# A change to a kernel

A Trainium2 kernel in raw Bass. Each change is traced through the code before it is run; then its result is given, and at the end why.

## The inputs

From the reference program:

~~~python
kernel_name = 'mk_gps_d1_gnn_r8_7035f7'
~~~

The reference program's inputs, by name, type and shape:

~~~text
x: float32 [6250, 256]
src: int32 [100000]
dst: int32 [100000]
edge_type_8: int32 [100000]
L0_gnn_bases: float32 [2, 30, 256, 256]
L0_gnn_coeffs: float32 [2, 8, 30]
L0_gnn_self_loops: float32 [2, 256, 256]
L0_mix_wq: float32 [256, 256]
L0_mix_bq: float32 [256]
L0_mix_wk: float32 [256, 256]
L0_mix_bk: float32 [256]
L0_mix_wv: float32 [256, 256]
L0_mix_bv: float32 [256]
L0_mix_wo: float32 [256, 256]
L0_mix_bo: float32 [256]
L0_ffn_router_w: float32 [32, 256]
L0_ffn_router_b: float32 [32]
L0_ffn_W1: float32 [32, 256, 64]
L0_ffn_b1: float32 [32, 64]
L0_ffn_W2: float32 [32, 64, 256]
L0_ffn_b2: float32 [32, 256]
~~~

## The kernel

This version passes the check below. Parts that the changes do not touch are left out, as marked.

~~~python
from contextlib import ExitStack
import numpy as np
import concourse.bass as bass
from concourse import mybir
F32 = mybir.dt.float32
F32R = mybir.dt.float32r
BF16 = mybir.dt.bfloat16
I32 = mybir.dt.int32
ALU = mybir.AluOpType
ACT = mybir.ActivationFunctionType
AX = mybir.AxisListType
ds = bass.ds
P = 128
N, D = 6250, 256
NB = -(-N // P)
NP = NB * P
LAST = N - (NB - 1) * P
H2 = D // P
NE = 100000
NT = -(-NE // P)
R = 8
NBASE = 30
TPG = 4
NG = -(-NT // TPG)
NTP = NG * TPG
RG = 16
FREE = 2
HALF = 2
ROW = D + 4
SKIP = 1 << 20
XS, XG = 16, 4
WARM = 116
HD = 32
E, HID = 32, 64
MAXT = (NP + E * (P - 1)) // P
EPS = 1e-5
PAD_DST = 8 * N
assert MAXT % XS == 0
def take(eng, sem, n=1):
    eng.wait_ge(sem, n)
    eng.sem_inc(sem, -n)
SEEN = {}
def reach(eng, sem, n=1):
    SEEN[sem.name] = SEEN.get(sem.name, 0) + n
    eng.wait_ge(sem, SEEN[sem.name])
class Scope:
    def __init__(self, nc, ctx, tag):
        self.nc, self.ctx, self.tag = nc, ctx, tag
    def sb(self, name, shape, dt=F32):
        return self.ctx.enter_context(self.nc.sbuf_tensor(f"{self.tag}_{name}", shape, dt))
    def ps(self, name, shape, dt=F32):
        return self.ctx.enter_context(self.nc.psum_tensor(f"{self.tag}_{name}", shape, dt))
    def sem(self, name):
        return self.nc.alloc_semaphore(f"{self.tag}_{name}")
class Shared:
    def __init__(self, nc, ctx):
        s = Scope(nc, ctx, "g")
        self.xT = s.sb("xT", [P, H2, NP])
        self.dst = s.sb("dst", [P, NTP])
        self.idx = s.sb("idx", [P, NTP], I32)
        self.bound = s.sb("bound", [1, P], I32)
        self.reuse = s.sb("reuse", [1, NG - RG], I32)
        self.iota = s.sb("iota", [P, P])
        self.ident = s.sb("ident", [P, P])
        self.zero = s.sb("zero", [P, P], BF16)
        self.blockno = s.sb("blockno", [P, NB + 1])
        self.dinv = s.sb("dinv", [P, NB])
        self.nodei = s.sb("nodei", [P, NB], I32)
        self.one = s.sb("one", [P, P], BF16)
        self.notri = s.sb("notri", [P, P], BF16)
        self.kvn = s.sb("kvn", [P, H2, P + P // HD])
        self.dve_own, self.scattered = s.sem("dve_own"), s.sem("scattered")
        self.agg_sems = {n: s.sem(n) for n in ("groups_in", "gate", "ring_ok", "agg_ok", "agg_free",
                                               *(f"oh_ok{h}" for h in range(HALF)), *(f"oh_free{h}" for h in range(HALF)))}
        dram = lambda name, shape, dt: nc.dram_tensor(name, shape, dt).ap()
        self.table = [dram(f"table{l}", (NP * R, D), F32) for l in range(2)]
        self.x1T = dram("x1T", (NP, D), F32)
        self.wrel = dram("wrel", (2 * 4 * R, D * D // 4), F32)
        self.bounds = dram("bounds", (P,), I32)
        self.bucket = dram("bucket", (MAXT * P, ROW), F32)
def by_input(ap):
    return ap.rearrange("r (p o) -> p r o", p=D // 4)
def load_weights(eng, g, wr, l, sem, lo=0, hi=D // 4):
    for q in range(4):
        at, p = (l * 4 + q) * R, q % 2 * (P // 2)
        eng.dma_start(wr[p + lo:p + hi, q // 2, :].rearrange("p (r o) -> p r o", r=R),
                      by_input(g.wrel[at:at + R, :])[lo:hi, :, :]).then_inc(sem, 16)
WEIGHTS_IN = 16 * 4
def table_rows(g, l, b):
    return g.table[l][ds(b * (P * R), P * R), :].rearrange("(p r) d -> p (r d)", r=R)
def startup(nc, g, a):
    G = 7
    NCH = NB // G
    PIECE = 2048
    NPC = D * D // 4 // PIECE
    NW = 2 * NPC
    BUF = 3
    AHEAD = 6
    CH = [(lo, lo + 512) for lo in range(0, R * D, 512)]
    NC = len(CH)
    NPAIR = (NB + 1) // 2
    with ExitStack() as ctx:
        s = Scope(nc, ctx, "pre")
        xs = s.sb("xs", [P, NB, D])
        st = s.sb("st", [P, G, 6])
        mv = s.sb("mv", [P, 2, G, 2])
        sd = s.sb("sd", [P, 2, 2, G])
        eps = s.sb("eps", [P, 1])
        edge = xs[:, 0:2 * G, :].rearrange("p b d -> p (b d)").bitcast(I32)
        dsti, eti, srci, dl = (edge[:, k * NTP:(k + 1) * NTP] for k in range(4))
        before = s.sb("before", [P, NG - 1])
# ... lines 112 to 119 left out
        idi = s.sb("idi", [P, P], I32)
        cf = s.sb("cf", [4 * NBASE, 2, 4 * R])
        bs = s.sb("bs", [4 * NBASE, BUF, PIECE])
        wst = s.sb("wst", [4 * R, 2, PIECE])
        rows = s.sb("rows", [P, 2, R * D])
        high = s.sb("high", [P, 2, H2, P], F32R)
        low = s.sb("low", [P, 2, H2, P], F32R)
        whigh = s.sb("whigh", [P, H2, R * D], F32R)
        wlow = s.sb("wlow", [P, H2, R * D], F32R)
        psum = s.ps("psum", [P, 8, 512])
        pT = psum[:, 4:6, :].rearrange("p k (j n) -> p (k j) n", j=2)
        x_in = [s.sem(f"x_in{c}") for c in range(NCH)]
        x_pad, io, const_ok, e_in = (s.sem(n) for n in ("x_pad", "io", "const_ok", "e_in"))
        var_ok, std_ok, xn_ok, xT_ps, xT_ok = (s.sem(n) for n in ("var_ok", "std_ok", "xn_ok", "xT_ps", "xT_ok"))
        bi_ok, bi_out, bound_in = (s.sem(n) for n in ("bi_ok", "bi_out", "bound_in"))
        cf_zero, cf_in, w_ps, w_sb = (s.sem(n) for n in ("cf_zero", "cf_in", "w_ps", "w_sb"))
        wr_in = [s.sem(f"wr_in{k}") for k in range(2)]
        bs_in = [s.sem(f"bs_in{k}") for k in range(BUF)]
        w_out = [s.sem(f"w_out{k}") for k in range(2)]
        whigh_ok, wlow_ok, high_ok, low_ok, chunk_ok, chunk_free = (s.sem(n) for n in (
            "whigh_ok", "wlow_ok", "high_ok", "low_ok", "chunk_ok", "chunk_free"))
        stored = [s.sem(f"stored{k}") for k in range(2)]
        dve_own = g.dve_own
        bases = [a["L0_gnn_bases"][l].rearrange("b (q i) o -> q b (i o)", q=4) for l in range(2)]
        block = ctx.enter_context(nc.Block())
        def piece_after(b):
            return NPC + b if NPC + b < NW else None
        @block.sync
        def _(eng):
            def rows_in(c):
                full = G if c < NCH - 1 else G - 1
                eng.dma_start(xs[:, c * G:c * G + full, :],
                              a["x"][c * G * P:(c * G + full) * P, :].rearrange("(b p) d -> p b d", p=P)).then_inc(x_in[c], 16)
            def load(n):
                l, c = divmod(n, NPC)
                if n >= BUF:
                    eng.wait_ge(w_ps, 4 * (n - BUF + 1))
                for q in range(4):
                    eng.dma_start(bs[q * NBASE:(q + 1) * NBASE, n % BUF, :],
                                  bases[l][q, :, c * PIECE:(c + 1) * PIECE]).then_inc(bs_in[n % BUF], 16)
            for n in range(NPC):
                load(n)
            rows_in(0)
            rows_in(1)
            for j, (lo, hi) in enumerate(((0, NPC - 1), (NPC - 1, NPC))):
                for k in range(2):
                    eng.wait_ge(w_out[k], 16 * ((hi + 1 - k) // 2))
                load_weights(eng, g, rows, 0, wr_in[j], lo * PIECE // D, hi * PIECE // D)
            for n in range(NPC, NPC + BUF):
                rows_in(n - NPC + 2)
                load(n)
            for c in range(2 + BUF, NCH):
                rows_in(c)
            eng.wait_ge(x_pad, 1)
            eng.dma_start(xs[0:LAST, NB - 1, :], a["x"][(NB - 1) * P:N, :]).then_inc(x_in[NCH - 1], 16)
            for n in range(NPC + BUF, NW):
                load(n)
        @block.gpsimd
        def _(eng):
            eng.memset(cf[:, :, :], 0.0).then_inc(cf_zero, 1)
            eng.memset(xs[:, NB - 1, :], 0.0).then_inc(x_pad, 1)
            eng.iota(idi[:, :], [[-1, P]], base=0, channel_multiplier=1).then_inc(io, 1)
            eng.iota(iti[:, :], [[1, P]], base=0, channel_multiplier=0).then_inc(io, 1)
            eng.iota(bni[:, :], [[P, NB + 1]], base=0, channel_multiplier=0).then_inc(io, 1)
            eng.iota(b128i[:, :], [[1, 1]], base=0, channel_multiplier=P).then_inc(io, 1)
            eng.iota(uio[:, :], [[1, NG - RG]], base=2, channel_multiplier=0).then_inc(io, 1)
            eng.iota(g.nodei[:, :], [[P, NB]], base=0, channel_multiplier=1).then_inc(io, 1)
            eng.memset(g.one[:, :], -1.0).then_inc(io, 1)
            eng.wait_ge(io, 7)
            nc.gpsimd.affine_select(out=g.notri[:, :], in_=g.one[:, :], compare_op=ALU.is_ge, fill=0.0, base=0,
                                    pattern=[[-1, P]], channel_multiplier=1).then_inc(io, 1)
            eng.wait_ge(xT_ps, G)
            eng.dma_start(dsti[:, :], a["dst"]).then_inc(e_in, 16)
            eng.dma_start(eti[:, :], a["edge_type_8"]).then_inc(e_in, 16)
            eng.dma_start(srci[:, :], a["src"]).then_inc(e_in, 16)
            eng.dma_start(dl[:, :], a["dst"][P - 1:P, :].to_broadcast([P, NTP])).then_inc(e_in, 16)
            eng.wait_ge(bi_ok, 1)
            eng.dma_start(g.bounds.rearrange("(p c) -> p c", c=1), bi[:, :]).then_inc(bi_out, 16)
            eng.wait_ge(bi_out, 16)
            eng.dma_start(g.bound[:, :], g.bounds.rearrange("(a w) -> a w", a=1)).then_inc(bound_in, 16)
            eng.wait_ge(bound_in, 16)
        @block.vector
        def _(eng):
            V = nc.vector
            def seq(ins):
                ins.then_inc(dve_own, 1)
                reach(eng, dve_own)
            def stats(c):
                eng.wait_ge(x_in[c], 16 if c < NCH - 1 else 32)
                for j in range(G):
                    ins = V.bn_stats(st[:, j, :], xs[:, c * G + j, :])
                seq(ins)
                for j in range(G):
                    ins = V.bn_aggr(mv[:, c % 2, j, :], st[:, j, :])
                ins.then_inc(var_ok, 1)
            def norm(c):
                eng.wait_ge(std_ok, c + 1)
                seq(V.reciprocal(sd[:, c % 2, 1, :], sd[:, c % 2, 0, :]))
                for j in range(G):
                    ins = V.tensor_scalar(xs[:, c * G + j, :], xs[:, c * G + j, :], mv[:, c % 2, j, 0:1],
                                          sd[:, c % 2, 1, j:j + 1], ALU.subtract, ALU.mult)
                ins.then_inc(xn_ok, 1)
            def low_part(b):
                eng.wait_ge(high_ok, b + 1)
                if b >= 2:
                    eng.wait_ge(chunk_ok, NC * (b - 1))
                V.tensor_tensor(low[:, b % 2, :, :], g.xT[:, :, b * P:(b + 1) * P], high[:, b % 2, :, :],
                                ALU.subtract).then_inc(low_ok, 1)
            def edges():
                eng.wait_ge(e_in, 64)
                V.tensor_copy(g.dst[:, :], dsti[:, :])
                V.scalar_tensor_tensor(out=g.idx[:, :], in0=srci[:, :], scalar=float(R), in1=eti[:, :],
                                       op0=ALU.mult, op1=ALU.add)
                last = dl[:, TPG - 1:(NG - 1) * TPG:TPG]
                seq(V.tensor_scalar(before[:, :], last, b128[:, 0:1], None, ALU.is_lt))
                seq(V.tensor_reduce(bf[:, :], before[:, :], AX.X, ALU.add))
                V.tensor_copy(bi[:, :], bf[:, :]).then_inc(bi_ok, 1)
                seq(V.tensor_scalar(ush[:, :], dl[0:1, TPG - 1:(NG - RG) * TPG:TPG], 7, None, ALU.logical_shift_right))
                seq(V.tensor_tensor(g.reuse[:, :], ush[:, :], uio[:, :], ALU.add))
            V.memset(eps[:, :], EPS)
            eng.wait_ge(io, 5)
            V.tensor_scalar(g.ident[:, :], idi[:, :], 0.0, None, ALU.is_equal).then_inc(const_ok, 1)
            eng.wait_ge(io, 8)
            V.memset(g.one[:, :], 1.0)
            V.memset(g.zero[:, :], 0.0)
            V.tensor_copy(g.iota[:, :], iti[:, :])
            V.tensor_copy(g.blockno[:, :], bni[:, :])
            seq(V.tensor_copy(b128[:, :], b128i[:, :]))
            stats(0)
            norm(0)
            stats(1)
            for n, (lo, hi) in enumerate(CH):
                eng.wait_ge(whigh_ok, n + 1)
                V.tensor_tensor(wlow[:, :, lo:hi], rows[:, :, lo:hi], whigh[:, :, lo:hi], ALU.subtract).then_inc(wlow_ok, 1)
                if n == 0:
                    low_part(0)
            norm(1)
            for b in range(1, NB):
                low_part(b)
                c, late = divmod(b - 1, 2)
                if c + 2 < NCH:
                    norm(c + 2) if late else stats(c + 2)
                elif c + 2 == NCH and not late:
                    edges()
        @block.tensor
        def _(eng):
            def turn(b):
                if b % G == 0:
                    eng.wait_ge(xn_ok, b // G + 1)
                if b >= 4 and b % 2 == 0:
                    eng.wait_ge(xT_ok, b // 2 - 1)
                for h in range(H2):
                    mm = nc.tensor.transpose(pT[:, b % 4, h * P:(h + 1) * P], xs[:, b, h * P:(h + 1) * P],
                                             g.ident[:, :])
                if b % 2 or b == NB - 1:
                    mm.then_inc(xT_ps, 1)
            def weights(n):
                eng.wait_ge(bs_in[n % BUF], 64 * (n // BUF + 1))
                for q in range(4):
                    i = 4 * n + q
                    if i >= 2:
                        eng.wait_ge(w_sb, i - 1)
                    nc.tensor.matmul(psum[0:4 * R, 6 + i % 2, :], cf[:, n // NPC, :], bs[:, n % BUF, q * 512:(q + 1) * 512],
                                     start=True, stop=True).then_inc(w_ps, 1)
            def multiply(b):
                eng.wait_ge(low_ok, b + 1)
                x, w = (high[:, b % 2, :, :], low[:, b % 2, :, :]), (whigh, wlow)
                for n, (lo, hi) in enumerate(CH):
                    if b == 0:
                        eng.wait_ge(wlow_ok, n + 1)
                    else:
                        eng.wait_ge(chunk_free, NC * (b - 1) + n + 1)
                    for h in range(H2):
                        for i, j in ((0, 0), (0, 1), (1, 0)):
                            mm = nc.tensor.matmul(psum[:, n, 0:hi - lo], x[i][:, h, :], w[j][:, h, lo:hi],
                                                  start=(h == i + j == 0), stop=(h == H2 - 1 and i == 1))
                    mm.then_inc(chunk_ok, 1)
            eng.wait_ge(const_ok, 1)
            eng.wait_ge(cf_in, 128)
            for n in range(NPC):
                weights(n)
            for b in range(AHEAD):
                turn(b)
            for b in range(NB):
                multiply(b)
                if piece_after(b) is not None:
                    weights(piece_after(b))
                if b + AHEAD < NB:
                    turn(b + AHEAD)
        @block.scalar
        def _(eng):
            def root(c):
                eng.wait_ge(var_ok, c + 1)
                nc.scalar.activation(sd[:, c % 2, 0, :], mv[:, c % 2, :, 1], ACT.Sqrt, bias=eps[:, :]).then_inc(std_ok, 1)
            def turned(b):
                n = min(2, NB - b)
                eng.wait_ge(xT_ps, b // 2 + 1)
                nc.scalar.copy(g.xT[:, :, b * P:(b + n) * P].rearrange("p h (k n) -> p k h n", k=n),
                               pT[:, b % 4:b % 4 + n, :].rearrange("p k (h n) -> p k h n", h=H2)).then_inc(xT_ok, 1)
            def weights(n):
                if n >= 2:
                    eng.wait_ge(w_out[n % 2], 16 * (n // 2))
                for q in range(4):
                    i = 4 * n + q
                    eng.wait_ge(w_ps, i + 1)
                    nc.scalar.copy(wst[:, n % 2, q * 512:(q + 1) * 512], psum[0:4 * R, 6 + i % 2, :]).then_inc(w_sb, 1)
                eng.wait_ge(w_sb, 4 * n + 4)
                l, c = divmod(n, NPC)
                eng.dma_start(g.wrel[l * 4 * R:(l + 1) * 4 * R, c * PIECE:(c + 1) * PIECE], wst[:, n % 2, :]).then_inc(w_out[n % 2], 16)
            def high_part(b):
                eng.wait_ge(xT_ok, b // 2 + 1)
                nc.scalar.copy(high[:, b % 2, :, :], g.xT[:, :, b * P:(b + 1) * P]).then_inc(high_ok, 1)
            def store(b):
                if b >= 2:
                    eng.wait_ge(stored[b % 2], 16 * (b // 2))
                for n, (lo, hi) in enumerate(CH):
                    eng.wait_ge(chunk_ok, NC * b + n + 1)
                    nc.scalar.copy(rows[:, b % 2, lo:hi], psum[:, n, 0:hi - lo]).then_inc(chunk_free, 1)
                eng.wait_ge(chunk_free, NC * (b + 1))
                eng.dma_start(table_rows(g, 0, b), rows[:, b % 2, :]).then_inc(stored[b % 2], 16)
            eng.wait_ge(cf_zero, 1)
            for l in range(2):
                for q in range(4):
                    eng.dma_start(cf[q * NBASE:(q + 1) * NBASE, l, q * R:(q + 1) * R], a["L0_gnn_coeffs"][l]).then_inc(cf_in, 16)
            for n in range(NPC):
                weights(n)
            root(0)
            for b in range(0, AHEAD, 2):
                turned(b)
            high_part(0)
            for j in range(2):
                eng.wait_ge(wr_in[j], WEIGHTS_IN)
            for lo, hi in CH:
                nc.scalar.copy(whigh[:, :, lo:hi], rows[:, :, lo:hi]).then_inc(whigh_ok, 1)
            root(1)
            eng.wait_ge(wlow_ok, NC)
            for b in range(NB):
                if b + 1 < NB:
                    high_part(b + 1)
                store(b)
                if piece_after(b) is not None:
                    weights(piece_after(b))
                if b % 2 == 0 and b // 2 + 2 < NCH:
                    root(b // 2 + 2)
                if b + AHEAD < NB and ((b + AHEAD) % 2 or b + AHEAD == NB - 1):
                    turned((b + AHEAD) // 2 * 2)
            for k in range(2):
                eng.wait_ge(stored[k], 16 * ((NB + 1 - k) // 2))
                eng.wait_ge(w_out[k], 16 * NW // 2)
class Aggregate:
    def __init__(self, nc, s, g, l):
        self.nc, self.g, self.l = nc, g, l
        self.width = D + 1 if l == 0 else D
        self.ring = s.sb("ring", [P, RG, TPG, ROW])
        self.col = s.sb("col", [P, P])
        self.oh = s.sb("oh", [P, HALF, TPG // HALF, P])
        self.pagg = s.ps("pagg", [P, 2, 512])
        sems = g.agg_sems
        self.pairs = s.sem("pairs")
        self.groups_in, self.gate, self.ring_ok = sems["groups_in"], sems["gate"], sems["ring_ok"]
        self.landed = [s.sem(f"landed{j}") for j in range(RG)]
        self.agg_ok, self.agg_free = sems["agg_ok"], sems["agg_free"]
        self.oh_ok = [sems[f"oh_ok{h}"] for h in range(HALF)]
        self.oh_free = [sems[f"oh_free{h}"] for h in range(HALF)]
    def groups_of(self, eng, b):
        return (eng.value_load(self.g.bound[0:1, ds(b, 1)], min_val=0, max_val=NG - 1),
                eng.value_load(self.g.bound[0:1, ds(b + 1, 1)], min_val=0, max_val=NG - 1))
    def count(self, eng, between=None):
        for q in range(NG):
            eng.wait_ge(self.landed[q % RG], 16 * sum(min(TPG, NT - p * TPG) for p in range(q % RG, q + 1, RG)))
            eng.sem_inc(self.groups_in, 1)
            if between:
                between(q)
    def gather(self, eng):
        for q in range(NG):
            if q >= RG and q % FREE == 0:
                last = eng.value_load(self.g.reuse[0:1, q + FREE - 1 - RG:q + FREE - RG], min_val=2, max_val=NG + NB)
                eng.wait_ge(self.pairs, last)
                eng.sem_inc(self.gate, 1)
            for t in range(min(TPG, NT - q * TPG)):
                at = q * TPG + t
                eng.indirect_dma_start(self.ring[:, q % RG, t, 0:D], None, self.g.table[self.l][:, :],
                                       bass.IndirectOffsetOnAxis(ap=self.g.idx[:, at:at + 1], axis=0)
                                       ).then_inc(self.landed[q % RG], 16)
    def begin(self, eng):
# ... lines 405 to 411 left out
    def end(self, eng):
        for h in range(HALF):
            take(eng, self.oh_free[h])
# ... lines 415 to 424 left out
    def sum(self, eng, b, k):
# ... lines 426 to 429 left out
        with eng.Fori(q0, q1 + 1) as q:
            eng.wait_ge(self.groups_in, q + 1)
            for h in range(HALF):
                take(eng, self.oh_ok[h])
                for i in range(n):
# ... lines 435 to 438 left out
                    if t == 0:
                        mm.then_inc(self.pairs, 1)
                    elif i == n - 1:
                        mm.then_inc(self.oh_free[h], 1)
        nc.tensor.matmul(pagg[:, k, 0:2], g.zero[:, :], g.zero[:, 0:2], start=False, stop=True,
                         skip_group_check=True).then_inc(self.agg_ok, 1)
def gnn_first(nc, g, a):
    W = 2
    CW = R * D // (2 * W)
    with ExitStack() as ctx:
        s = Scope(nc, ctx, "gnn0")
        agg = Aggregate(nc, s, g, 0)
        rows = s.sb("rows", [P, 2, R * D])
        whigh = s.sb("whigh", [P, H2, R * D], F32R)
        wlow = s.sb("wlow", [P, H2, R * D], F32R)
# ... lines 454 to 474 left out
        pkv = s.ps("pkv", [P, 512])
        wr_in, kv_in, zrow_ok, zeroed = (s.sem(n) for n in ("wr_in", "kv_in", "zrow_ok", "zeroed"))
        xn_ok, xT_ps, high_ok, low_ok, split_ok = (s.sem(n) for n in ("xn_ok", "xT_ps", "high_ok", "low_ok", "split_ok"))
        chunk_ok, chunk_free, rows_ok = (s.sem(n) for n in ("chunk_ok", "chunk_free", "rows_ok"))
# ... lines 479 to 488 left out
        def _(eng):
            ZT = MAXT // XS
            def zeros(q):
                if q % 12 == 6 and q // 12 < XS:
                    c = q // 12
                    eng.dma_start(g.bucket[c * ZT * P:(c + 1) * ZT * P, :].rearrange("(t p) d -> p t d", p=P),
                                  zrow[:, :].unsqueeze(1).to_broadcast([P, ZT, ROW])).then_inc(zeroed, 16)
            load_weights(eng, g, rows, 1, wr_in)
            eng.dma_start(ws[:, :, :], a["L0_gnn_self_loops"][0].rearrange("(h p) o -> p h o", p=P)).then_inc(kv_in, 16)
            eng.dma_start(wkv[:, :, 0:D], mat("L0_mix_wk")).then_inc(kv_in, 16)
            eng.dma_start(wkv[:, :, D:2 * D], mat("L0_mix_wv")).then_inc(kv_in, 16)
            eng.dma_start(bkv[:, 0:D], row("L0_mix_bk")).then_inc(kv_in, 16)
            eng.dma_start(bkv[:, D:2 * D], row("L0_mix_bv")).then_inc(kv_in, 16)
            eng.wait_ge(zrow_ok, 2)
            agg.count(eng, zeros)
            eng.wait_ge(zeroed, 16 * XS)
            eng.wait_ge(kv_in, 80)
            eng.wait_ge(wr_in, WEIGHTS_IN)
        @block.gpsimd
        def _(eng):
            agg.gather(eng)
        @block.vector
        def _(eng):
            V = nc.vector
            def seq(ins):
                ins.then_inc(dve_own, 1)
                reach(eng, dve_own)
            def low_part(k):
                reach(eng, high_ok)
                V.tensor_tensor(low[:, :, :], x1T[:, k, :, :], high[:, :, :],
                                ALU.subtract).then_inc(low_ok, 1)
            def keys(k):
                reach(eng, er_ok)
                V.scalar_tensor_tensor(out=kf[:, k, :], in0=ke[:, k, :], scalar=1.0, in1=kr[:, k, :],
                                       op0=ALU.min, op1=ALU.add).then_inc(kf_ok, 1)
# ... lines 524 to 573 left out
        def _(eng):
            def own(b):
                for h in range(H2):
                    mm = nc.tensor.matmul(po[:, 0:D], g.xT[:, h, b * P:(b + 1) * P], ws[:, h, :], start=(h == 0), stop=(h == H2 - 1))
                mm.then_inc(own_ps, 1)
            def project(b):
                reach(eng, p_free)
                for h in range(H2):
                    mm = nc.tensor.matmul(pk[:, :], g.xT[:, h, b * P:(b + 1) * P], wkv[:, h, :], start=(h == 0), stop=(h == H2 - 1))
                mm.then_inc(p_ok, 1)
            def outer(k, last=False):
                reach(eng, kf_ok)
                n = LAST if last else P
                for h in range(H2):
                    mm = nc.tensor.matmul(pkv[:, h * D:h * D + P + 2], kf[0:n, k, h * P:(h + 1) * P], vb[0:n, k, h, :],
                                          start=False, stop=(last and h == H2 - 1), skip_group_check=True)
                if last:
                    mm.then_inc(kv_done, 1)
            def multiply():
                reach(eng, low_ok)
                x, w = (high, low), (whigh, wlow)
                for n in range(2 * W):
                    reach(eng, chunk_free)
                    for h in range(H2):
                        for i, j in ((0, 0), (0, 1), (1, 0)):
                            mm = nc.tensor.matmul(pm[:, n % W, 0:CW], x[i][:, h, :], w[j][:, h, n * CW:(n + 1) * CW],
                                                  start=(h == i + j == 0), stop=(h == H2 - 1 and i == 1))
                    mm.then_inc(chunk_ok, 1)
            def step(b, k, prev):
                own(b)
                agg.sum(eng, b, k)
                project(b)
                if prev:
                    outer(1 - k)
                    multiply()
                reach(eng, xn_ok)
                for h in range(H2):
                    mm = nc.tensor.transpose(pT[:, h * P:(h + 1) * P], xn[:, h * P:(h + 1) * P], g.ident[:, :])
                mm.then_inc(xT_ps, 1)
            reach(eng, agg.ring_ok)
            eng.wait_ge(kv_in, 80)
            eng.wait_ge(split_ok, H2 + 1)
            nc.tensor.matmul(pkv[:, 0:2], g.zero[:, :], g.zero[:, 0:2], start=True, stop=False, skip_group_check=True)
            for b in range(NB):
                step(b, b % 2, b > 0)
            outer((NB - 1) % 2, last=True)
            multiply()
            eng.sem_inc(agg.groups_in, -NG)
        @block.scalar
        def _(eng):
            def high_part(k):
                reach(eng, kept[k], 16)
                reach(eng, xT_ps)
                nc.scalar.copy(x1T[:, k, :, :], pT[:, 0:D].rearrange("p (h n) -> p h n", h=H2)).then_inc(x1T_ok, 1)
                reach(eng, x1T_ok)
                nc.scalar.copy(high[:, :, :], x1T[:, k, :, :]).then_inc(high_ok, 1)
            def keep(b, k):
                eng.dma_start(g.x1T[ds(b * P, P), :], x1T[:, k, :, :].rearrange("p h n -> p (h n)")).then_inc(kept[k], 16)
            def own_part():
                reach(eng, own_ps)
                nc.scalar.copy(own[:, :], po[:, 0:D]).then_inc(own_ok, 1)
            def store(b, k):
                reach(eng, stored[k], 16)
                for n in range(2 * W):
                    reach(eng, chunk_ok)
                    ins = nc.scalar.copy(rows[:, k, n * CW:(n + 1) * CW], pm[:, n % W, 0:CW])
                    ins.then_inc(chunk_free if n < 2 * W - 1 else rows_ok, 1)
                reach(eng, rows_ok)
                eng.sem_inc(chunk_free, 1)
                eng.dma_start(table_rows(g, 1, b), rows[:, k, :]).then_inc(stored[k], 16)
            def step(b, k, prev):
                if prev:
                    high_part(1 - k)
                own_part()
                if prev:
                    keep(b - 1, 1 - k)
                if prev:
                    store(b - 1, 1 - k)
                reach(eng, kt_ok)
                nc.scalar.activation(ke[:, k, :], kt[:, k, :], ACT.Exp)
                nc.scalar.activation(kr[:, k, :], kt[:, k, :], ACT.Relu).then_inc(er_ok, 1)
            eng.sem_inc(chunk_free, W)
            for k in range(2):
                eng.sem_inc(stored[k], 16)
                eng.sem_inc(kept[k], 16)
            eng.wait_ge(wr_in, WEIGHTS_IN)
            for h in range(H2):
                nc.scalar.copy(whigh[:, h, :], rows[:, h, :]).then_inc(split_ok, 1)
            for b in range(NB):
                step(b, b % 2, b > 0)
            high_part((NB - 1) % 2)
            store(NB - 1, (NB - 1) % 2)
            keep(NB - 1, (NB - 1) % 2)
            for k in range(2):
                reach(eng, stored[k], 16)
                reach(eng, kept[k], 16)
def gnn_second(nc, g, a, r):
    with ExitStack() as ctx:
# ... lines 672 to 677 left out
        on = s.sb("on", [P, 2, D])
# ... lines 679 to 705 left out
        FIRST, TURNS, RANKS, END = -5, NB + 2, NB + 4, NB + 5
        C = P // HD
        mat = lambda name: a[name].rearrange("(h p) d -> p h d", p=P)
        block = ctx.enter_context(nc.Block())
        def steps(eng, step, end):
            for n in range(FIRST, end + 1):
                step(n, n % 2, lambda lag: 0 <= n + lag < NB)
        @block.sync
        def _(eng):
            eng.dma_start(wq[:, :, :], mat("L0_mix_wq")).then_inc(q_in, 16)
            eng.dma_start(bq[:, :], a["L0_mix_bq"]).then_inc(q_in, 16)
            eng.dma_start(wo[:, :, :], mat("L0_mix_wo")).then_inc(load, 16)
            eng.dma_start(ws[:, :, :], a["L0_gnn_self_loops"][1].rearrange("(h p) o -> p h o", p=P)).then_inc(load, 16)
            eng.dma_start(bo[:, :], a["L0_mix_bo"].rearrange("(o d) -> o d", o=1).to_broadcast([P, D])).then_inc(load, 16)
            eng.dma_start(rb[:, :], a["L0_ffn_router_b"].rearrange("(o d) -> o d", o=1).to_broadcast([P, E])).then_inc(load, 16)
            eng.dma_start(rw[:, :, :], a["L0_ffn_router_w"].rearrange("(h p) e -> p h e", p=P)).then_inc(load, 16)
            agg.count(eng)
        @block.gpsimd
        def _(eng):
            agg.gather(eng)
        @block.vector
        def _(eng):
            V = nc.vector
            def seq(ins):
                ins.then_inc(dve_own, 1)
                reach(eng, dve_own)
            def heads(ap):
                return ap.rearrange("p h (c e) -> p h c e", e=HD)
# ... lines 734 to 813 left out
        def _(eng):
            def step(n, k, there):
                j, more = 1 - k, there(3)
                if there(0):
                    agg.sum(eng, n, k)
                if there(3) or there(1) or there(-2) or there(-5):
                    reach(eng, normed)
                if FIRST < n <= TURNS:
                    reach(eng, copied)
                if there(0):
                    reach(eng, x1T_in[k], 16)
                    for h in range(H2):
                        nc.tensor.matmul(po[:, k, 0:D], turned[:, h, :], wo[:, h, :], start=(h == 0), stop=False)
                    for h in range(H2):
                        mm = nc.tensor.matmul(po[:, k, 0:D], x1T[:, k, h, :], ws[:, h, :], start=False, stop=(h == H2 - 1))
                if there(-5):
                    nc.tensor.matmul(po[:, k, D:D + E], g.one[:, :], r.acc[:, j, :], start=True, stop=False)
                    mm = nc.tensor.matmul(po[:, k, D:D + E], g.notri[:, :], r.oh[:, ds((n - 5) * E, E)], start=False, stop=True)
                for lag, src, at in ((1, on, 0), (-2, xf, H2)):
                    if there(lag):
                        for h in range(H2):
                            mm = nc.tensor.transpose(pT[:, at + h, :], src[:, j, h * P:(h + 1) * P], g.ident[:, :])
                if not more and (there(0) or there(-5)):
                    mm.then_inc(projected, 1)
                if there(-3):
                    for h in range(H2):
                        mm = nc.tensor.matmul(pq[:, D:D + E], turned[:, H2 + h, :], rw[:, h, :], start=(h == 0), stop=(h == H2 - 1))
                if there(5):
                    for o in range(H2):
                        for h in range(H2):
                            mm = nc.tensor.matmul(pq[:, o * P:(o + 1) * P], wq[:, h, o * P:(o + 1) * P], g.xT[:, h, (n + 5) * P:(n + 6) * P],
                                                  start=(h == 0), stop=(h == H2 - 1))
                if n <= TURNS:
                    mm.then_inc(queried, 1)
                if more:
                    for h in range(H2):
                        mm = nc.tensor.matmul(pnd[:, k, h * (P + C):(h + 1) * (P + C)], qf[:, j, h, :], g.kvn[:, h, :],
                                              start=True, stop=True)
                    mm.then_inc(projected, 1)
            eng.wait_ge(q_in, 32)
            eng.wait_ge(load, 80)
            steps(eng, step, RANKS)
            eng.sem_inc(agg.groups_in, -NG)
        @block.scalar
        def _(eng):
            def step(n, k, there):
                reach(eng, queried)
                if there(5):
                    for h in range(H2):
                        nc.scalar.activation(qe[:, k, h, :], pq[:, h * P:(h + 1) * P], ACT.Exp, bias=bq[:, h:h + 1])
                        ins = nc.scalar.activation(qr[:, k, h, :], pq[:, h * P:(h + 1) * P], ACT.Relu, bias=bq[:, h:h + 1])
                if there(-3):
                    nc.scalar.copy(lg[:, k, :], pq[:, D:D + E])
                    var = r.x2[:, ds(n - 3, 1), D + 2:D + 3].rearrange("p o d -> p (o d)")
                    ins = nc.scalar.activation(sd[:, k, :], var, ACT.Sqrt, bias=eps[:, :])
                if there(5) or there(-3):
                    ins.then_inc(grown, 1)
                lo, hi = (0 if there(1) else H2), (2 * H2 if there(-2) else H2)
                if lo < hi:
                    ins = nc.scalar.copy(turned[:, lo:hi, :], pT[:, lo:hi, :])
                else:
                    ins = nc.scalar.copy(idle[:, :], bq[:, 0:1])
                if n < TURNS:
                    ins.then_inc(copied, 1)
                if there(0):
                    rows = LAST if n == NB - 1 else P
                    eng.dma_start(xb[0:rows, k, :], a["x"][ds(n * P, rows), :]).then_inc(xb_in[k], 16)
                if there(1):
                    eng.dma_start(x1T[:, 1 - k, :, :].rearrange("p h n -> p (h n)"), g.x1T[ds((n + 1) * P, P), :]).then_inc(x1T_in[1 - k], 16)
            eng.wait_ge(q_in, 32)
            eng.wait_ge(eps_ok, 1)
            steps(eng, step, TURNS)
class Routed:
    def __init__(self, s):
        self.x2 = s.sb("x2", [P, NB, ROW])
        self.oh = s.sb("oh", [P, NB * E], BF16)
        self.rank = s.sb("rank", [P, NB])
        self.acc = s.sb("acc", [P, 2, E], BF16)
def experts(nc, g, a, r, out):
    with ExitStack() as ctx:
# ... lines 894 to 911 left out
        psum = s.ps("psum", [P, 8, 512])
        pc = psum
        pT, ph, py = psum[:, 0:2, :], psum[0:HID, 2:4, :], psum[:, 4:6, :]
# ... lines 915 to 922 left out
        EARLY = 8
        def experts_of(eng, t):
            return nc.values_load_multi_w_load_instructions(
                tei[0:1, t:t + XG], engines=[eng.engine], min_val=0, max_val=E - 1,
                skip_runtime_bounds_check_because="a tile's expert is limited to E - 1 when it is made")[1]
        @block.sync
        def _(eng):
            eng.dma_start(w1[:, :, :], a["ffn_first"]).then_inc(w_in, 16)
            eng.dma_start(w2[:, :, :], a["ffn_second"]).then_inc(w_in, 16)
            eng.wait_ge(scattered, 16 * NB)
            for c in range(MAXT // XG):
                lo = c * XG % XS
                for u in range(lo, lo + XG):
                    if c * XG >= XS:
                        eng.wait_ge(landed[u], 16 * (c * XG // XS))
                eng.dma_start(xb[:, lo:lo + XG, :], g.bucket[c * XG * P:(c + 1) * XG * P, :].rearrange("(t p) d -> p t d", p=P)
                              ).then_inc(x_in[c % (XS // XG)], 16)
            for k in range(XS):
                eng.wait_ge(landed[k], 16 * (MAXT // XS))
        @block.gpsimd
        def _(eng):
            for b in range(NB):
                if b == 0 or b == EARLY:
                    eng.wait_ge(pos_ok, 1 if b == 0 else 2)
                eng.indirect_dma_start(g.bucket[:, :], bass.IndirectOffsetOnAxis(ap=posi[:, b:b + 1], axis=0),
                                       r.x2[:, b, :], None).then_inc(scattered, 16)
                if b == NB - 5:
                    eng.sem_inc(nearly, 1)
            for t in range(MAXT):
                eng.wait_ge(y_ok, t + 1)
                eng.indirect_dma_start(out[:, :], bass.IndirectOffsetOnAxis(ap=xb[:, t % XS, D:D + 1].bitcast(I32), axis=0),
                                       xb[:, t % XS, 0:D], None, bounds_check=N - 1, oob_is_err=False
                                       ).then_inc(landed[t % XS], 16)
        @block.tensor
        def _(eng):
            def turn(t):
                for h in range(H2):
                    mm = nc.tensor.transpose(pT[:, t % 2, h * P:(h + 1) * P], xf[:, t % 8, h * P:(h + 1) * P], g.ident[:, :])
                mm.then_inc(xT_ps, 1)
            def hidden(t):
                for h in range(H2):
                    mm = nc.tensor.matmul(ph[:, t % 2, 0:P], ws[:, t % 4, h * HID:(h + 1) * HID], xT[:, t % 2, h, :],
                                          start=(h == 0), stop=(h == H2 - 1))
                mm.then_inc(h_ps, 1)
            def result(t):
                nc.tensor.matmul(py[:, t % 2, 0:D], hT[:, t % 2, :],
                                 w2[:, ds(of[t // XG][t % XG], 1), :].rearrange("p o d -> p (o d)"),
                                 start=True, stop=True).then_inc(y_ps, 1)
            nc.tensor.matmul(pc[:, 4, 0:E], g.one[:, :], r.acc[:, (NB + 3) % 2, :], start=True, stop=True).then_inc(cnt_ps, 1)
            eng.wait_ge(tiles_ok, 1)
            eng.wait_ge(w_in, 32)
            of = []
            eng.wait_ge(nearly, 1)
            for n in range(WARM):
                nc.tensor.matmul(psum[:, 6 + n % 2, :], g.one[:, :], r.oh[:, 0:512], start=True, stop=True)
            for t in range(MAXT + 4):
                if t % XG == 0 and t < MAXT:
                    of.append(experts_of(eng, t))
                if t >= 6:
                    eng.wait_ge(y_ok, t - 5)
                if t >= 4:
                    eng.wait_ge(h_ok, t - 3)
                if 2 <= t < MAXT + 2:
                    eng.wait_ge(xT_ok, t - 1)
                if t < MAXT:
                    eng.wait_ge(xf_ok, t + 1)
                    turn(t)
                if 2 <= t < MAXT + 2:
                    hidden(t - 2)
                if t >= 4:
                    result(t - 4)
        @block.vector
        def _(eng):
            V = nc.vector
            def seq(ins):
                ins.then_inc(dve_own, 1)
                reach(eng, dve_own)
            def norm(t):
                if t % XG == 0:
                    eng.wait_ge(x_in[t % XS // XG], 16 * (t // XS + 1))
                if t >= 8:
                    eng.wait_ge(xT_ps, t - 7)
                x = xb[:, t % XS, :]
                V.tensor_scalar(xf[:, t % 8, :], x[:, 0:D], x[:, D + 1:D + 2], x[:, D + 2:D + 3],
                                ALU.subtract, ALU.mult).then_inc(xf_ok, 1)
            def result(t):
                eng.wait_ge(y_ps, t + 1)
                x = xb[:, t % XS, 0:D]
                V.scalar_tensor_tensor(out=x, in0=py[:, t % 2, 0:D], scalar=0.0, in1=x, op0=ALU.max, op1=ALU.add).then_inc(y_ok, 1)
            row = g.iota[:, 0:E]
            V.memset(hT[HID:HID + 1, :, :], 1.0).then_inc(ones_ok, 1)
            seq(V.tensor_tensor(less[:, :, :], row.unsqueeze(1).to_broadcast([P, E, E]),
                                row.unsqueeze(2).to_broadcast([P, E, E]), ALU.is_lt))
            eng.wait_ge(cnt_ps, 1)
            seq(V.tensor_scalar(cnt[:, 0, :], pc[:, 4, 0:E], float(P - 1), None, ALU.add))
            seq(V.tensor_copy(cnti[:, 0, :], cnt[:, 0, :]))
            seq(V.tensor_scalar(cnti[:, 1, :], cnti[:, 0, :], 7, None, ALU.logical_shift_right))
            seq(V.tensor_copy(cnt[:, 1, :], cnti[:, 1, :]))
            seq(V.tensor_tensor(less[:, :, :], less[:, :, :], cnt[:, 1, :].unsqueeze(1).to_broadcast([P, E, E]), ALU.mult))
            seq(V.tensor_reduce(cnt[:, 2, :], less[:, :, :], AX.X, ALU.add))
            seq(V.tensor_scalar(cnt[:, 3, :], cnt[:, 2, :], float(P), None, ALU.mult))
            by_block = lambda ap, lo, hi: ap[:, lo * E:hi * E].rearrange("p (b e) -> p b e", e=E)
            for lo, hi in ((0, EARLY), (EARLY, NB)):
                seq(V.tensor_tensor(by_block(part, lo, hi), by_block(r.oh, lo, hi),
                                    cnt[:, 3, :].unsqueeze(1).to_broadcast([P, hi - lo, E]), ALU.mult))
                seq(V.tensor_reduce(pos[:, 0, lo:hi], by_block(part, lo, hi), AX.X, ALU.add))
                seq(V.tensor_tensor(pos[:, 1, lo:hi], pos[:, 0, lo:hi], r.rank[:, lo:hi], ALU.add))
                V.tensor_copy(posi[:, lo:hi], pos[:, 1, lo:hi]).then_inc(pos_ok, 1)
            seq(V.tensor_tensor(cnt[:, 0, :], cnt[:, 1, :], cnt[:, 2, :], ALU.add))
            seq(V.tensor_tensor(tl[:, :, :], cnt[0:1, 0, :].unsqueeze(1).to_broadcast([1, MAXT, E]),
                                g.iota[0:1, 0:MAXT].unsqueeze(2).to_broadcast([1, MAXT, E]), ALU.is_le))
            seq(V.tensor_reduce(te[:, :], tl[:, :, :], AX.X, ALU.add))
            V.tensor_scalar(tei[:, :], te[:, :], float(E - 1), None, ALU.min).then_inc(tiles_ok, 1)
            for t in range(6):
                norm(t)
            for t in range(MAXT):
                if t + 6 < MAXT:
                    norm(t + 6)
                result(t)
        @block.scalar
        def _(eng):
            def turned(t):
                if t % XG == 0:
                    of.append(experts_of(eng, t))
                if t >= 2:
                    eng.wait_ge(h_ps, t - 1)
                nc.scalar.copy(ws[:, t % 4, :].unsqueeze(1), w1[:, ds(of[-1][t % XG], 1), :])
                eng.wait_ge(xT_ps, t + 1)
                nc.scalar.copy(xT[:, t % 2, :, :], pT[:, t % 2, 0:D].rearrange("p (h n) -> p h n", h=H2)).then_inc(xT_ok, 1)
            def hidden(t):
                if t >= 2:
                    eng.wait_ge(y_ps, t - 1)
                eng.wait_ge(h_ps, t + 1)
                nc.scalar.activation(hT[0:HID, t % 2, :], ph[:, t % 2, 0:P], ACT.Relu,
                                     bias=ws[0:HID, t % 4, H2 * HID:]).then_inc(h_ok, 1)
            eng.wait_ge(ones_ok, 1)
            eng.wait_ge(tiles_ok, 1)
            eng.wait_ge(w_in, 32)
            of = []
            for t in range(MAXT + 2):
                if t < MAXT:
                    turned(t)
                if t >= 2:
                    hidden(t - 2)
# ... lines 1067 to 1079 left out
        experts(nc, g, a, r, out)
def by_partition(edges, fill):
    padded = np.full((NTP * P,), fill, edges.dtype)
    padded[:NE] = edges
    return np.ascontiguousarray(padded.reshape(NTP, P).T)
def kernel(**inputs):
    import concourse.bacc as bacc
    from concourse.bass_utils import run_bass_kernel_spmd
    layout = dict(inputs)
    layout["src"] = by_partition(np.asarray(inputs["src"]), 0)
    layout["dst"] = by_partition(np.asarray(inputs["dst"]), PAD_DST)
    layout["edge_type_8"] = by_partition(np.asarray(inputs["edge_type_8"]), 0)
    layout["L0_gnn_coeffs"] = np.asarray(inputs["L0_gnn_coeffs"]).transpose(0, 2, 1)
    layout["L0_mix_bq"] = np.asarray(inputs["L0_mix_bq"]).reshape(H2, P).T
    layout["L0_ffn_router_w"] = np.asarray(inputs["L0_ffn_router_w"]).T
    first = np.zeros((P, E, H2 * HID + 1), np.float32)
    first[:, :, :H2 * HID] = np.asarray(layout.pop("L0_ffn_W1")).reshape(E, H2, P, HID).transpose(2, 0, 1, 3).reshape(P, E, H2 * HID)
    first[:HID, :, H2 * HID] = np.asarray(layout.pop("L0_ffn_b1")).T
    layout["ffn_first"] = first
    layout["ffn_second"] = np.concatenate([np.asarray(layout.pop("L0_ffn_W2")).transpose(1, 0, 2),
                                           np.asarray(layout.pop("L0_ffn_b2"))[None]])
    nc = bacc.Bacc("TRN2", target_bir_lowering=False, num_devices=1)
    arrays, a = {}, {}
    for name, value in layout.items():
        value = np.ascontiguousarray(value)
        arrays[f"in_{name}"] = value
        a[name] = nc.dram_tensor(f"in_{name}", value.shape, mybir.dt.from_np(value.dtype), kind="ExternalInput").ap()
    out = nc.dram_tensor("out", (N, D), F32, kind="ExternalOutput").ap()
    program(nc, a, out)
    result = run_bass_kernel_spmd(nc, [arrays], core_ids=[0])
    return result.results[0]["out"]
~~~

## The check

Each version is built for the chip and then run in the instruction-level simulator with its race detector on. The run must end, and the outputs must be finite and agree with the reference within bounds. A version can fail by a data race, a semaphore race, a deadlock, NaN or inf, wrong values, a read of memory that it has not written, or a refusal by the build. The simulator fills memory that was never written with NaN and refuses most reads of bytes that still belong to an earlier tile.

## Change 1, to the kernel above

~~~diff
--- before.py
+++ after.py
@@ -95,6 +95,7 @@
     NPC = D * D // 4 // PIECE
     NW = 2 * NPC
     BUF = 3
+    WB = 4
     AHEAD = 6
     CH = [(lo, lo + 512) for lo in range(0, R * D, 512)]
     NC = len(CH)
@@ -132,16 +133,21 @@
         x_pad, io, const_ok, e_in = (s.sem(n) for n in ("x_pad", "io", "const_ok", "e_in"))
         var_ok, std_ok, xn_ok, xT_ps, xT_ok = (s.sem(n) for n in ("var_ok", "std_ok", "xn_ok", "xT_ps", "xT_ok"))
         bi_ok, bi_out, bound_in = (s.sem(n) for n in ("bi_ok", "bi_out", "bound_in"))
-        cf_zero, cf_in, w_ps, w_sb = (s.sem(n) for n in ("cf_zero", "cf_in", "w_ps", "w_sb"))
+        cf_in, w_ps, w_sb = (s.sem(n) for n in ("cf_in", "w_ps", "w_sb"))
         wr_in = [s.sem(f"wr_in{k}") for k in range(2)]
         bs_in = [s.sem(f"bs_in{k}") for k in range(BUF)]
-        w_out = [s.sem(f"w_out{k}") for k in range(2)]
+        w_out = [s.sem(f"w_out{k}") for k in range(WB)]
         whigh_ok, wlow_ok, high_ok, low_ok, chunk_ok, chunk_free = (s.sem(n) for n in (
             "whigh_ok", "wlow_ok", "high_ok", "low_ok", "chunk_ok", "chunk_free"))
         stored = [s.sem(f"stored{k}") for k in range(2)]
         dve_own = g.dve_own
         bases = [a["L0_gnn_bases"][l].rearrange("b (q i) o -> q b (i o)", q=4) for l in range(2)]
         block = ctx.enter_context(nc.Block())
+        def stage(n):
+            if n % WB < 2 or n >= NPC:
+                return wst[:, n % 2, :]
+            at = 4 * G + (n % WB - 2) * (PIECE // D)
+            return xs[0:4 * R, at:at + PIECE // D, :].rearrange("p b d -> p (b d)")
         def piece_after(b):
             return NPC + b if NPC + b < NW else None
         @block.sync
@@ -157,14 +163,15 @@
                 for q in range(4):
                     eng.dma_start(bs[q * NBASE:(q + 1) * NBASE, n % BUF, :],
                                   bases[l][q, :, c * PIECE:(c + 1) * PIECE]).then_inc(bs_in[n % BUF], 16)
+            eng.dma_start(cf[:, :, :], a["coeff_blocks"]).then_inc(cf_in, 16)
             for n in range(NPC):
                 load(n)
             rows_in(0)
+            for j, (lo, hi) in enumerate(((0, NPC - 1), (NPC - 1, NPC))):
+                for k in range(WB):
+                    eng.wait_ge(w_out[k], 16 * ((hi + WB - 1 - k) // WB))
+                load_weights(eng, g, rows, 0, wr_in[j], lo * PIECE // D, hi * PIECE // D)
             rows_in(1)
-            for j, (lo, hi) in enumerate(((0, NPC - 1), (NPC - 1, NPC))):
-                for k in range(2):
-                    eng.wait_ge(w_out[k], 16 * ((hi + 1 - k) // 2))
-                load_weights(eng, g, rows, 0, wr_in[j], lo * PIECE // D, hi * PIECE // D)
             for n in range(NPC, NPC + BUF):
                 rows_in(n - NPC + 2)
                 load(n)
@@ -176,7 +183,6 @@
                 load(n)
         @block.gpsimd
         def _(eng):
-            eng.memset(cf[:, :, :], 0.0).then_inc(cf_zero, 1)
             eng.memset(xs[:, NB - 1, :], 0.0).then_inc(x_pad, 1)
             eng.iota(idi[:, :], [[-1, P]], base=0, channel_multiplier=1).then_inc(io, 1)
             eng.iota(iti[:, :], [[1, P]], base=0, channel_multiplier=0).then_inc(io, 1)
@@ -247,19 +253,17 @@
             seq(V.tensor_copy(b128[:, :], b128i[:, :]))
             stats(0)
             norm(0)
-            stats(1)
             for n, (lo, hi) in enumerate(CH):
                 eng.wait_ge(whigh_ok, n + 1)
                 V.tensor_tensor(wlow[:, :, lo:hi], rows[:, :, lo:hi], whigh[:, :, lo:hi], ALU.subtract).then_inc(wlow_ok, 1)
                 if n == 0:
                     low_part(0)
-            norm(1)
             for b in range(1, NB):
                 low_part(b)
                 c, late = divmod(b - 1, 2)
-                if c + 2 < NCH:
-                    norm(c + 2) if late else stats(c + 2)
-                elif c + 2 == NCH and not late:
+                if c + 1 < NCH:
+                    norm(c + 1) if late else stats(c + 1)
+                elif c + 1 == NCH and not late:
                     edges()
         @block.tensor
         def _(eng):
@@ -295,7 +299,7 @@
                                                   start=(h == i + j == 0), stop=(h == H2 - 1 and i == 1))
                     mm.then_inc(chunk_ok, 1)
             eng.wait_ge(const_ok, 1)
-            eng.wait_ge(cf_in, 128)
+            eng.wait_ge(cf_in, 16)
             for n in range(NPC):
                 weights(n)
             for b in range(AHEAD):
@@ -317,15 +321,16 @@
                 nc.scalar.copy(g.xT[:, :, b * P:(b + n) * P].rearrange("p h (k n) -> p k h n", k=n),
                                pT[:, b % 4:b % 4 + n, :].rearrange("p k (h n) -> p k h n", h=H2)).then_inc(xT_ok, 1)
             def weights(n):
-                if n >= 2:
-                    eng.wait_ge(w_out[n % 2], 16 * (n // 2))
+                l, c = divmod(n, NPC)
+                k, earlier = (c % 2, NPC // WB + c // 2) if l else (c % WB, c // WB)
+                if earlier:
+                    eng.wait_ge(w_out[k], 16 * earlier)
                 for q in range(4):
                     i = 4 * n + q
                     eng.wait_ge(w_ps, i + 1)
-                    nc.scalar.copy(wst[:, n % 2, q * 512:(q + 1) * 512], psum[0:4 * R, 6 + i % 2, :]).then_inc(w_sb, 1)
+                    nc.scalar.copy(stage(n)[:, q * 512:(q + 1) * 512], psum[0:4 * R, 6 + i % 2, :]).then_inc(w_sb, 1)
                 eng.wait_ge(w_sb, 4 * n + 4)
-                l, c = divmod(n, NPC)
-                eng.dma_start(g.wrel[l * 4 * R:(l + 1) * 4 * R, c * PIECE:(c + 1) * PIECE], wst[:, n % 2, :]).then_inc(w_out[n % 2], 16)
+                eng.dma_start(g.wrel[l * 4 * R:(l + 1) * 4 * R, c * PIECE:(c + 1) * PIECE], stage(n)).then_inc(w_out[k], 16)
             def high_part(b):
                 eng.wait_ge(xT_ok, b // 2 + 1)
                 nc.scalar.copy(high[:, b % 2, :, :], g.xT[:, :, b * P:(b + 1) * P]).then_inc(high_ok, 1)
@@ -337,10 +342,6 @@
                     nc.scalar.copy(rows[:, b % 2, lo:hi], psum[:, n, 0:hi - lo]).then_inc(chunk_free, 1)
                 eng.wait_ge(chunk_free, NC * (b + 1))
                 eng.dma_start(table_rows(g, 0, b), rows[:, b % 2, :]).then_inc(stored[b % 2], 16)
-            eng.wait_ge(cf_zero, 1)
-            for l in range(2):
-                for q in range(4):
-                    eng.dma_start(cf[q * NBASE:(q + 1) * NBASE, l, q * R:(q + 1) * R], a["L0_gnn_coeffs"][l]).then_inc(cf_in, 16)
             for n in range(NPC):
                 weights(n)
             root(0)
@@ -351,7 +352,6 @@
                 eng.wait_ge(wr_in[j], WEIGHTS_IN)
             for lo, hi in CH:
                 nc.scalar.copy(whigh[:, :, lo:hi], rows[:, :, lo:hi]).then_inc(whigh_ok, 1)
-            root(1)
             eng.wait_ge(wlow_ok, NC)
             for b in range(NB):
                 if b + 1 < NB:
@@ -359,13 +359,14 @@
                 store(b)
                 if piece_after(b) is not None:
                     weights(piece_after(b))
-                if b % 2 == 0 and b // 2 + 2 < NCH:
-                    root(b // 2 + 2)
+                if b % 2 == 0 and b // 2 + 1 < NCH:
+                    root(b // 2 + 1)
                 if b + AHEAD < NB and ((b + AHEAD) % 2 or b + AHEAD == NB - 1):
                     turned((b + AHEAD) // 2 * 2)
             for k in range(2):
                 eng.wait_ge(stored[k], 16 * ((NB + 1 - k) // 2))
-                eng.wait_ge(w_out[k], 16 * NW // 2)
+            for k in range(WB):
+                eng.wait_ge(w_out[k], 16 * (NPC // WB + (NPC // 2 if k < 2 else 0)))
 class Aggregate:
     def __init__(self, nc, s, g, l):
         self.nc, self.g, self.l = nc, g, l
@@ -1089,7 +1090,11 @@
     layout["src"] = by_partition(np.asarray(inputs["src"]), 0)
     layout["dst"] = by_partition(np.asarray(inputs["dst"]), PAD_DST)
     layout["edge_type_8"] = by_partition(np.asarray(inputs["edge_type_8"]), 0)
-    layout["L0_gnn_coeffs"] = np.asarray(inputs["L0_gnn_coeffs"]).transpose(0, 2, 1)
+    coeffs = np.asarray(layout.pop("L0_gnn_coeffs"))
+    blocks = np.zeros((4, NBASE, 2, 4, R), np.float32)
+    for q in range(4):
+        blocks[q, :, :, q, :] = coeffs.transpose(2, 0, 1)
+    layout["coeff_blocks"] = blocks.reshape(4 * NBASE, 2, 4 * R)
     layout["L0_mix_bq"] = np.asarray(inputs["L0_mix_bq"]).reshape(H2, P).T
     layout["L0_ffn_router_w"] = np.asarray(inputs["L0_ffn_router_w"]).T
     first = np.zeros((P, E, H2 * HID + 1), np.float32)
~~~

### Trace

**Step 1. The hunks in order.**
- `WB = 4` is added.
- Semaphores: `cf_zero` goes and `w_out` becomes 4 semaphores.
- `stage(n)` is added. It returns a slot of `wst`, or 8 blocks of `xs[0:32]`.
- Sync: one DMA fills `cf` from `coeff_blocks`. `load_weights` moves ahead of `rows_in(1)` and waits over 4 semaphores.
- Gpsimd: the memset of `cf` goes.
- Vector: `stats(1)`/`norm(1)` move into the block loop, and all later chunks and `edges()` come later.
- Tensor: the `cf_in` wait is 16 instead of 128.
- Scalar: `weights` takes new slots and waits, the coefficient DMAs go, `root` shifts, and the final waits change.
- Host: `coeff_blocks` replaces `L0_gnn_coeffs`.

**Step 2. Constants.** NPC = 16384/2048 = 8, NW = 16, NB = 49, NCH = 7, NC = 4. PIECE//D = 8.

**Step 3. Is `cf` fully and correctly written before PE reads it?** The old layout was `cf[q*30+b, l, q*8+r]` = coeffs[l, r, b]. On the host, `coeffs.transpose(2, 0, 1)` gives (b, l, r) of shape (30, 2, 8). The target `blocks[q, :, :, q, :]` uses integers as basic indices, so it also has shape (30, 2, 8). The reshape to (120, 2, 32) puts the value at row q*30+b, l, column q*8+r, and zeros elsewhere. The DMA covers all of `cf[:, :, :]`, so the memset is not needed. PE waits `eng.wait_ge(cf_in, 16)`, the full increment of the only DMA on that semaphore. The printed readers of the popped name are all removed.

**Step 4. Which bytes does `stage` name?** n = 0,4 give wst slot 0 and n = 1,5 slot 1. n = 2,6 give `xs[0:32, 28:36]` and n = 3,7 give `xs[0:32, 36:44]`. From n = 8 on, `wst[:, n % 2]` is used. The xs view flattens 8 contiguous blocks to 2048 floats, matching the wrel columns. ScalarE writes SBUF from partition 0, which is legal. Block 44 is the end, inside 49.

**Step 5. Slot reuse in `weights`.** For n = 4..7, k = n%4 and earlier = 1, so the wait is `w_out[k]` ≥ 16, meaning piece n-4 has left. For n = 8, l = 1, c = 0, k = 0, earlier = 2: wait 32, pieces 0 and 4. For n = 9: `w_out[1]` ≥ 32, pieces 1 and 5. For n = 10: `w_out[0]` ≥ 48, with piece 8. For n = 15: c = 7, k = 1, earlier = 5: 80, pieces 1,5,9,11,13. Since each wait covers all earlier increments of that semaphore, two DMAs never fill one count together. The final waits are 16*(2+4) = 96 for k<2 and 32 for k = 2,3. The actual increments are 6 and 2. They agree.

**Step 6. Do the sync waits cover the pieces read back?** With hi = 7, (10, 9, 8, 7 - by k)//4 gives 2, 2, 2, 1. Pieces 0..6 give exactly 2, 2, 2, 1. With hi = 8, 11//4, 10//4, 9//4, 8//4 give 2 each, which is all eight. Piece 7 on `w_out[3]` is issued only after count 16, so the 16 wait means piece 3 alone. The read ranges are partition rows 0..56 and 56..64, the same columns as those pieces.

**Step 7. Can x rows land on staged pieces?** Chunk 4 writes blocks 28..34, chunk 5 blocks 35..41, chunk 6 blocks 42..47. All three are issued by sync after the j = 1 waits, where `w_out[2]` and `w_out[3]` are at 32. Each DMA's full count means the staging read ended, and the ScalarE copies before it are ordered by `eng.wait_ge(w_sb, 4 * n + 4)`. The early `rows_in(0)` and `rows_in(1)` touch 0..13, and the gpsimd memset touches block 48 only. Vector work on block 28 on waits `x_in[4]`. No overlap is left unordered. The lines between `before` and `idi` are left out, so any alias there cannot be read.

**Step 8. Prologue: can the moved load block itself?** Sync waits for pieces 0..7 to leave. ScalarE makes them first, PE computes them from `load(0..7)`, issued earlier, with waits on `w_ps` up to 4*(7-2) = 20, met as PE goes. `rows_in(0)` precedes the waits. Then PE turn(0) needs xn_ok 1, which needs root(0), which follows ScalarE's eight pieces. `turned(0,2,4)` need only blocks 0..5 of chunk 0. `wr_in` then arrives, and whigh and wlow proceed. Nothing here needs chunk 1.

**Step 9. First block trips with the later chunk 1.** Scalar b = 0: high_part(1), store(0), weights(8), root(1), which waits var_ok 2. Vector after the CH loop does low_part(1) (high_ok 2), then stats(1) (x_in[1] 16), so var_ok reaches 2. PE b = 0: multiply(0), weights(8), turn(6), all in chunk 0. Scalar b = 1: high_part(2) (xT_ok 2, done), store(1), weights(9), turned(6), which waits xT_ps 4. PE turn(7) supplies that and waits xn_ok 2. Vector b = 2: low_part(2) needs high_ok 3, given before `turned(6)`, and chunk_ok 4. Then norm(1) needs std_ok 2, given at b = 0. The cycle suspected here is broken, because high_part(2) precedes turned(6) on ScalarE.

**Step 10. Middle and last trips.** Chunk m has stats at vector b = 2m-1, root at scalar b = 2m-2, norm at b = 2m, and is first needed by turn(7m) on PE trip 7m-6. For m = 2: root(2) at b = 2 waits stats(2), after low_part(3), which needs high_ok 4 from the start of scalar b = 2 and chunk_ok 8 from multiply(1). norm(2) follows at 4 and is needed at trip 8. For m = 6: stats at 11, root at 10, norm at 12, needed at trip 36. Roots 1..6 run at b = 0..10 and norms 1..6 at 2..12, each once. `edges()` runs at b = 13 (c = 6, not late) and waits e_in, issued after xT_ps 7, PE trip 7. Vector has already given low_part(7), so this is reachable. Chunks 0 and 1 are transposed by then, so the `edge` overlay on blocks 0..13 is free.

**Step 11. Shared statistics buffers.** stats(m) always follows norm(m-1), as before. `mv[m%2]` was last read by root(m-2) and norm(m-2), and norm(m-2) had waited std_ok. `sd[m%2]` is rewritten by root(m) only after var_ok m+1, later than norm(m-2) on VectorE's strict FIFO. `st` is rewritten after norm's `seq` on the reciprocal, which was issued after the aggregates. `eps` is written before the first `var_ok`.

**Step 12. PSUM and the rest of sync.** Weight pieces keep banks 6 and 7 with `w_sb` ≥ i-1, and transposes keep 4 and 5. load(11) needs w_ps 36 from PE trip 0, while rows 5 and 6 are issued before it. Space does not grow: staging reuses xs. One more semaphore is allocated net; the printed groups give no sign of nearing the limit, though the total cannot be formed.

**Step 13. Weighing.** No fault follows from the printed lines. The riskiest new access is staging pieces 2, 3, 6, 7 in `xs[0:32, 28:44]`. It is closed by `eng.wait_ge(w_out[k], 16 * ((hi + WB - 1 - k) // WB))` ahead of every `rows_in(c)` with c ≥ 1. The next risk is the later chunk 1, closed by the order traced in step 9. The forecast is a pass.

Verdict before the run: it passes the check (chance of passing: 90 in 100).

### Result

The version passed the check. It also gave the right result on a Trainium2 chip.

## Why change 1 passed

A near version failed with a data race:

~~~text
RaceCondition: Single-core race (core 0)
WRITE(pre_xs) without proper synchronization with prior op READ(pre_xs) that updates pre_w_out2 to 16, but this WRITE only waited on pre_w_out2 >= 0. The prior op is SDMA packets on HWDGE queue of Activation (qActDynamicHW) engines 0,1,2,3,4,5,6,7,8,9,10,11,12,13,14,15 (#2 on engine 0).
Prior Instruction I-2262 : ACT DMACopy wait:S[pre_w_sb]>=12 out=[dt.float32@wrel_set+4096:[[16384, 32], [1, 2048]]] in=[dt.float32@pre_xs_set+7168:[[12544, 32], [1, 2048]]] queue=qActDynamicHW mode=Copy oob_is_err=True cce_op=AluOpType.bypass single_packet=False ant_dge_precooked=True  update:S[pre_w_out2]+=16
[cut]
~~~

From that version to this one:

~~~diff
--- before.py
+++ after.py
@@ -147,5 +147,5 @@
             if n % WB < 2 or n >= NPC:
                 return wst[:, n % 2, :]
-            at = (n % WB + 2) * G
+            at = 4 * G + (n % WB - 2) * (PIECE // D)
             return xs[0:4 * R, at:at + PIECE // D, :].rearrange("p b d -> p (b d)")
         def piece_after(b):
~~~

The easiest place to break is the pair of borrowed slots in `xs`. ScalarE fills the slot for piece 3 while the DMA of piece 2 may still be reading its own. Piece 3 has `earlier` = 0, so `weights(3)` waits for no `w_out` at all. Only disjoint bytes keep the two apart. `at = 4 * G + (n % WB - 2) * (PIECE // D)` gives starts 28 and 36, and each slot is `PIECE // D` = 8 blocks, so the slots are 28 to 35 and 36 to 43.

The near version had `(n % WB + 2) * G`, a stride of 7 blocks for slots of 8. Its slots were 28 to 35 and 35 to 42, sharing block 35. The message fits: I-2262 reads `pre_xs_set+7168`, and 7168 = 28 × 256. It waits for `pre_w_sb` >= 12, which is 4·2 + 4, so it is the DMA of piece 2. The racing write had waited only for `pre_w_out2 >= 0`. The writer is cut from the message; likely it is a `nc.scalar.copy` of piece 3 into block 35.

The deciding rule comes from the message: an engine's write over bytes that a DMA reads must be ordered after that DMA's completion, for example by a wait on its semaphore, directly or through another engine's wait. The DMA page adds that only the full 16 marks completion. Later `rows_in` transfers over these blocks are ordered by the `w_out[k]` waits on sync.

The trace in hindsight. The forecast was right. Step 4 decided it: it set the slots at `xs[0:32, 28:36]` and `xs[0:32, 36:44]`, which recount as disjoint. Step 5 gives reuse waits that also recount: 80 for piece 15, and finals of 96 and 32. The trace did not say that pieces 2 and 3 have no wait between them, so that disjointness alone protects them; it ranked the later x rows as riskiest. Step 7 left open an alias in the left-out lines and step 12 the semaphore total; the pass settles both for the build and the simulator.

To carry over. When a staging ring is extended into borrowed memory, compare the stride between slots with the slot length, because first-trip slots have no wait between them. Here 8 blocks per slot need a stride of at least 8.
